# A change to a kernel

A Trainium2 kernel in raw Bass. Each change is traced through the code before it is run; then its result is given, and at the end why.

## The inputs

From the reference program:

~~~python
kernel_name = 'mk_lm_tower_d1_tok_ids1024_r4_2e9097'
~~~

The reference program's inputs, by name, type and shape:

~~~text
x: int32 [8, 512]
L0_tok_freqs: float32 [18]
L0_tok_W: float32 [256, 36]
L0_tok_b: float32 [256]
L0_tok_pad_embed: float32 [256]
L0_attn_w_qkv: float32 [768, 256]
L0_attn_w_out: float32 [256, 256]
L0_ffn_W_fc: float32 [1024, 256]
L0_ffn_ln_w: float32 [1024]
L0_ffn_ln_b: float32 [1024]
L0_ffn_W_proj: float32 [256, 1024]
~~~

## The kernel

This version passes the check below. Parts that the changes do not touch are left out, as marked.

~~~python
import concourse.bass as bass
from concourse import mybir
from contextlib import ExitStack
F32 = mybir.dt.float32
BF16 = mybir.dt.bfloat16
F16 = mybir.dt.float16
I32 = mybir.dt.int32
ALU = mybir.AluOpType
ACT = mybir.ActivationFunctionType
AX = mybir.AxisListType
P = 128
NSEQ, TILES = 8, 4
SEQ = TILES * P
D, HID = 256, 1024
HEADS, HD = 16, 16
GROUPS, GH = 4, 4
KD = D // P
HC = HID // P
NFREQ = 18
FEAT = 2 * NFREQ + 2
NT = NSEQ * TILES
TICKS = 11
SLOTS = 6
ROWS = SLOTS * HD
MROWS = 3
LOOP = (2, 6)
LN_EPS = 1e-5
EPS = 1e-6
TWO_PI = 6.283185307179586
MAGIC = 1.5 * 2.0 ** 23
NEG = -1.0e30
PI_A = round(TWO_PI * 2 ** 9) / 2 ** 9
PI_B = round((TWO_PI - PI_A) * 2 ** 27) / 2 ** 27
PI_C = TWO_PI - PI_A - PI_B
MAX_CHUNKS = [(0, 0, 4), (1, 0, 2), (1, 2, 2)] + [(2, h, 1) for h in range(GH)] + [(3, h, 1) for h in range(GH)]
SCORE_CHUNKS = [(0, h, 1) for h in range(GH)] + [(1, h, 1) for h in range(GH)] + [(2, 0, 2), (2, 2, 2), (3, 0, 4)]
LAST_CHUNK = [3, 7, 9, 10]
P_OFF = [0, 4 * SEQ, 4 * SEQ + 4 * 384, 4 * SEQ + 4 * 384 + 4 * 256]
P_LEN = 4 * (512 + 384 + 256 + 128)
ZT_TICK = {0: 0, 1: 1, 2: 2, 3: 3, 5: 4, 6: 5, 7: 6, 8: 7}
BANK_ORDER = ([(0, n) for n in ("down0", "attn", "attnT0", "attnT1", "proj0", "proj1")]
              + [(1, n) for n in ("down1", "attn", "gamma", "xT0", "xT1")]
              + [(2, n) for n in ("attn", "bias")]
              + [(3, n) for n in ("zT0", "zT1", "zT2", "zT3", "attn", "zT4", "zT5", "zT6", "zT7")])
def within(s, lo, hi):
    return lo <= s <= hi if isinstance(s, int) else lo < hi
def at_most(n, most):
    return min(n, most) if isinstance(n, int) else n
def bank_present(s, g, name):
    if name in ("gamma", "bias"):
        return s == 0
    if name == "attn":
        return (1 <= s <= NSEQ) if g == 0 else (0 <= s < NSEQ)
    if name.startswith("down"):
        return 2 <= s <= NSEQ + 1
    return 1 <= s <= NSEQ
def bank_use(s, g, name):
    at = s if isinstance(s, int) else LOOP[0]
    n = sum(bank_present(x, gg, nm) for x in range(at) for gg, nm in BANK_ORDER)
    n += sum(bank_present(at, gg, nm) for gg, nm in BANK_ORDER[:BANK_ORDER.index((g, name))])
    if isinstance(s, int):
        return n
    each = sum(bank_present(LOOP[0], gg, nm) for gg, nm in BANK_ORDER)
    return s * each + (n - LOOP[0] * each)
def score_fill(s, g):
    if isinstance(s, int):
        return TICKS * min(max(4 * s + g, 0), NT) + 2 * TILES * min(max(s - 1 + (g > 2), 0), NSEQ)
    return (TICKS * 4 + 2 * TILES) * s + (TICKS * g + 2 * TILES * (-1 + (g > 2)))
def score_fill_at(s, g):
    return score_fill(s, g) + (2 * TILES if g == 2 and within(s, 1, NSEQ) else 0)
def layer_program(nc, x, freqs, tokw, tokb, tokpad, wqkv, wout, wfc, wproj, lnw, lnw_row, lnb,
                  rope_cos, rope_sin, ident_d, ident_d_b, tri_d, out):
    with ExitStack() as ctx:
        def sb(name, shape, dt):
            return ctx.enter_context(nc.sbuf_tensor(name, shape, dt))
        def pb(name):
            return ctx.enter_context(nc.psum_tensor(name, [P, 512], F32))
        def sem(name):
            return ctx.enter_context(nc.semaphore(name))
        feat_scr = nc.dram_tensor("feat_scr", [NSEQ, TILES, FEAT, P], F32, kind="Internal").ap()
        part_scr = nc.dram_tensor("part_scr", [NSEQ, 3, 4, P, SEQ], BF16, kind="Internal").ap()
        v_scr = nc.dram_tensor("v_scr", [NSEQ, P, TILES, HEADS, 2 * HD], F32, kind="Internal").ap()
        resid = sb("resid", [P, NSEQ, TILES, D], F32)
# ... lines 84 to 88 left out
        parts = [sb(f"parts{i}", [P, 4, SEQ], BF16) for i in range(3)]
# ... lines 90 to 97 left out
        w_tok = sb("w_tok", [P, D], F32)
        feat_cur = sb("feat_cur", [P, 2, P], F32)
        cos_t = sb("cos_t", [P, TILES, 2, 64], F32)
        sin_t = sb("sin_t", [P, TILES, 2, 64], F32)
        ident = sb("ident", [P, P], F32)
        ident_b = sb("ident_b", [P, P], BF16)
        tri = sb("tri", [P, P], BF16)
        xn = sb("xn", [P, D], F32)
        xn_t = sb("xn_t", [P, D], F32)
# ... lines 107 to 109 left out
        rest = sb("rest", [P, 512], F32)
# ... lines 111 to 123 left out
        st1, mv1, ve1, rs1 = sb("st1", [P, 6], F32), sb("mv1", [P, 2], F32), sb("ve1", [P, 1], F32), sb("rs1", [P, 1], F32)
# ... lines 125 to 144 left out
        pv_bank = pb("pv_bank")
        tile_bank = pb("tile_bank")
        qk_bank = pb("qk_bank")
# ... lines 148 to 152 left out
        dve_passed, pe_passed, pool_passed, sp_passed = sem("dve_passed"), sem("pe_passed"), sem("pool_passed"), sem("sp_passed")
        down_ready, prologue_set = sem("down_ready"), sem("prologue_set")
        feat_in = [sem(f"feat_in{g}") for g in range(4)]
        embedded, resid_kept, ln1_hop = sem("embedded"), sem("resid_kept"), sem("ln1_hop")
        ln1_var, ln1_rstd, ln1_done = sem("ln1_var"), sem("ln1_rstd"), sem("ln1_done")
        xnT_ps, xnT_sb, qk_ps, v_ps, v_kept = sem("xnT_ps"), sem("xnT_sb"), sem("qk_ps"), sem("v_ps"), sem("v_kept")
        rope_terms, rope_done, qkT_ps = sem("rope_terms"), sem("rope_done"), sem("qkT_ps")
        part_a, rest_done, part_b, part_c = sem("part_a"), sem("rest_done"), sem("part_b"), sem("part_c")
# ... lines 161 to 164 left out
        max_split, maxT_ps, maxT_sb = sem("max_split"), sem("maxT_ps"), sem("maxT_sb")
# ... lines 166 to 174 left out
        def wait(eng, s, n):
            if not isinstance(n, int) or n > 0:
                eng.wait_ge(s, n)
        def apart(eng, passed):
            eng.sem_inc(passed, 1)
        def walk(eng, step):
            for s in range(-2, LOOP[0]):
                for g in range(4):
                    step(s, g)
            with eng.Fori(LOOP[0], LOOP[1]) as s:
                for g in range(4):
                    step(s, g)
            for s in range(LOOP[1], NSEQ + 2):
                for g in range(4):
                    step(s, g)
        def max_group(s, g, lead):
            return (s, g + lead) if g + lead < 4 else (s + 1, g + lead - 4)
        block = ctx.enter_context(nc.Block())
        @block.sync
        def _(sp):
            sp.dma_start(xi[:, :], x).then_inc(x_in, 16)
            sp.dma_start(freq_sb[:, :], freqs).then_inc(x_in, 16)
            sp.dma_start(ident[:, :], ident_d).then_inc(w3_in, 16)
            sp.wait_ge(prologue_set, 1)
            sp.dma_start(w_tok[0:2 * NFREQ, :], tokw).then_inc(w3_in, 16)
            sp.dma_start(w_tok[2 * NFREQ:2 * NFREQ + 1, :], tokb).then_inc(w3_in, 16)
            sp.dma_start(w_tok[2 * NFREQ + 1:FEAT, :], tokpad).then_inc(w3_in, 16)
            sp.dma_start(ident_b[:, :], ident_d_b).then_inc(w3_in, 16)
            sp.dma_start(tri[:, :], tri_d).then_inc(w3_in, 16)
            sp.wait_ge(featT_sb, NT // 4)
            sp.wait_ge(thresholds, 1)
            sp.dma_start(feat_scr.rearrange("s t f p -> f (s t) p"),
                         feat_t.rearrange("f (j p) -> f j p", p=P)).then_inc(feat_out, 16)
            sp.wait_ge(feat_out, 16)
            def step(s, g):
                T = 4 * s + g
                if within(s, -2, NSEQ - 3):
                    wait(sp, embedded, T + 7)
                    sp.dma_start(feat_cur[0:FEAT, g % 2, :], feat_scr[s + 2, g]).then_inc(feat_in[g], 16)
                if g == 0 and within(s, -1, NSEQ - 2):
                    sp.wait_ge(part_c, 4 * (s + 2))
                    for i in range(3):
                        sp.dma_start(part_scr[s + 1, i].rearrange("c r t -> r c t"), parts[i][:, :, :]).then_inc(parts_out, 16)
                    sp.dma_start(v_scr[s + 1], v_stage[:, :, :, :]).then_inc(parts_out, 16)
                q, r = (s, 3) if g == 0 else (s + 1, g - 1)
                if within(q, 0, NSEQ - 1):
                    sp.wait_ge(parts_out, 64 * (q + 1))
                    apart(sp, sp_passed)
                    if within(q, 1, NSEQ):
                        sp.wait_ge(score_full, score_fill(s, g))
                    half = slice((r % 2) * 64, (r % 2) * 64 + 64)
                    for side, pack in ((0, q_pack), (2, k_pack)):
                        src = part_scr[q, :, side + r // 2, half, :].rearrange("i (d h) t -> i d (h t)", h=GH)
                        if side == 0:
                            views = [(0, 48, src[0:3]), (48, 80, src[0:2]), (80, 96, src[0:1])]
                        else:
                            views = [(0, 48, src[0:1].broadcast_to([3, HD, GH * SEQ])),
                                     (48, 80, src[1:2].broadcast_to([2, HD, GH * SEQ])), (80, 96, src[2:3])]
                        for a, b, view in views:
                            sp.dma_start(pack[a:b, r, :], view).then_inc(packs_in[r], 16)
                mq, mr = max_group(s, g, 1)
                if within(mq, 0, NSEQ - 1):
                    sp.wait_ge(maxT_sb, T + 2)
                    sp.dma_start(q_pack[ROWS:ROWS + MROWS, mr, :], max_rows[:, :]).then_inc(rows_in[mr], 16)
                if within(q, 0, NSEQ - 1):
                    if within(q, 1, NSEQ):
                        sp.wait_ge(pv_done, 4 * T)
                    sp.dma_start(v_cur[:, r, :, :, :], v_scr[q, :, :, r * GH:(r + 1) * GH, :]).then_inc(v_in[r], 16)
                if g < 2 and within(s, 2, NSEQ + 1):
                    sp.wait_ge(bank_read, bank_use(s, g, f"down{g}") + 1)
                    sp.dma_start(out[s - 2, 2 * g:2 * g + 2].rearrange("t p d -> p t d"), out_sb[:, g, :, :]).then_inc(stored[g], 16)
            walk(sp, step)
            for i in range(2):
                sp.wait_ge(stored[i], 16 * NSEQ)
        @block.gpsimd
        def _(pool):
            pool.memset(m_half[:, :], -0.5).then_inc(consts_set, 1)
            pool.memset(ones[:, :], 1.0).then_inc(consts_set, 1)
            pool.wait_ge(consts_set, 2)
            def pow_half(dst, src, var, rstd, n):
                pool.wait_ge(var, n)
                pool.tensor_tensor(dst, src, m_half[:, 0:dst.shape[1]], ALU.pow).then_inc(rstd, 1)
            def diagonal(s, g, kt, T):
                pool.wait_ge(score_read, score_fill_at(s, g) + LAST_CHUNK[kt] + 1)
                apart(pool, pool_passed)
                n = P * (TILES - kt)
                v = probs[:, P_OFF[kt]:P_OFF[kt] + GH * n].rearrange("p (h q) -> p h q", h=GH)[:, :, 0:P]
                pool.affine_select(out=v, in_=v, compare_op=ALU.is_ge, fill=0.0, base=0,
                                   pattern=[[0, GH], [1, P]], channel_multiplier=-1).then_inc(diag_done, 1)
            def step(s, g):
                T = 4 * s + g
                n = T + 9
                tile, score = within(s, -2, NSEQ - 3), within(s, 0, NSEQ - 1)
                if within(s if g else s - 1, 0, NSEQ - 1):
                    ps_, pg = (s, g - 1) if g else (s - 1, 3)
                    diagonal(ps_, pg, 3, T - 1)
                if g == 1 and within(s, 1, NSEQ):
                    pow_half(rs2[:, :], ve2[:, :], ln2_var, ln2_rstd, s)
                if g == 2 and within(s, 1, NSEQ):
                    pow_half(rs3[:, :], ve3[:, :], ln3_var, ln3_rstd, s)
                if tile:
                    pow_half(rs1[:, :], ve1[:, :], ln1_var, ln1_rstd, n)
                if score:
                    diagonal(s, g, 0, T)
                if tile:
                    pool.wait_ge(rope_terms, n)
                    wait(pool, qkT_ps, n - 1)
                    pool.tensor_tensor(roped[:, :], rope_a[:, :], rope_b[:, :], ALU.add).then_inc(rope_done, 1)
                if score:
                    diagonal(s, g, 1, T)
                if g == 1 and within(s, 1, NSEQ):
                    pool.wait_ge(ln2_done, 4 * s)
                    if isinstance(s, int) and s == 1:
                        pool.wait_ge(bank_read, bank_use(0, 2, "bias") + 1)
                    r4 = resid[:, s - 1, :, :]
                    pool.tensor_tensor(r4, r4, bias_row[:, :].unsqueeze(1).broadcast_to([P, TILES, D]), ALU.add).then_inc(biased, 1)
                if score:
                    diagonal(s, g, 2, T)
                if tile:
                    pool.wait_ge(part_b, n)
                    pool.tensor_tensor(parts[2][:, :, g * P:(g + 1) * P], rest[:, :].rearrange("p (c t) -> p c t", c=4),
                                       parts[1][:, :, g * P:(g + 1) * P], ALU.subtract).then_inc(part_c, 1)
            walk(pool, step)
        @block.scalar
        def _(act):
            act.dma_start(w_qkv[:, :, :], wqkv.rearrange("(c p) n -> p c n", p=P)).then_inc(weights_in, 16)
# ... lines 301 to 314 left out
            def exp_chunk(s, g, i, T):
                kt, h, nh = SCORE_CHUNKS[i]
                n = P * (TILES - kt)
                fill = score_fill_at(s, g) + i
                act.wait_ge(score_full, fill + 1)
                if i in (0, 4, 8, 10):
                    wait(act, pv_done, 4 * (T - 1) + kt + 1)
                a = P_OFF[kt] + h * n
                act.activation(probs[:, a:a + nh * n], score_bank[(g + i) % 2][:, 0:nh * n], ACT.Exp).then_inc(score_read, 1)
            def step(s, g):
                T = 4 * s + g
                n = T + 9
                tile, score, outp = within(s, -2, NSEQ - 3), within(s, 0, NSEQ - 1), within(s, 1, NSEQ)
                mq, mr = max_group(s, g, 1)
                if g == 2 and outp:
                    for b in range(2 * TILES):
                        fill = score_fill(s, g) + b
                        act.wait_ge(score_full, fill + 1)
                        act.activation(gelu[:, b // 2, (b % 2) * 512:(b % 2) * 512 + 512],
                                       score_bank[b % 2][:, :], ACT.Gelu).then_inc(score_read, 1)
                for t in range(TICKS):
                    if score:
                        exp_chunk(s, g, t, T)
                    if t == 1 and within(mq, 0, NSEQ - 1):
                        act.wait_ge(maxT_ps, T + 2)
                        if within(mq if mr else mq - 1, 0, NSEQ):
                            act.wait_ge(rows_in[(mr - 1) % 4], 16 * ((mq if mr else mq - 1) + 1))
                        act.activation(max_rows[:, :], qk_bank[0:3 * GH * TILES, 0:P // 2].bitcast(BF16), ACT.Copy).then_inc(maxT_sb, 1)
                    if t == 2 and tile:
                        act.wait_ge(embedded, n)
                        act.activation(resid[:, s + 2, g, :], tile_bank[:, 0:D], ACT.Copy).then_inc(resid_kept, 1)
                    if t == 3 and within(s if g else s - 1, 0, NSEQ - 1):
                        act.wait_ge(pv_done, 4 * T)
                        act.activation(o_sb[:, :], pv_bank[:, :], ACT.Copy).then_inc(o_kept, 1)
                    if t == 4 and tile:
                        act.wait_ge(xnT_ps, n)
                        act.activation(xn_t[:, :], tile_bank[:, D:2 * D], ACT.Copy).then_inc(xnT_sb, 1)
                    if g == 0 and t in (6, 7) and outp:
                        act.wait_ge(bank_full, bank_use(s, g, f"attnT{t - 6}") + 1)
                        act.activation(attn_t[:, t - 6, :], out_bank[:, :], ACT.Copy).then_inc(bank_read, 1)
                    if g == 1 and t in (6, 8) and outp:
                        i = (t - 6) // 2
                        act.wait_ge(bank_full, bank_use(s, g, f"xT{i}") + 1)
                        act.activation(x_hi[:, 2 * i:2 * i + 2, :, :].rearrange("p a c n -> p (a c n)"), out_bank[:, :], ACT.Copy).then_inc(x_hi_done, 1)
                    if t == 7 and tile:
                        act.wait_ge(v_ps, n)
                        if g == 0:
                            wait(act, parts_out, 64 * (s + 2))
                        act.activation(v_stage[:, g, :, 0:HD], tile_bank[:, 0:D].rearrange("p (h e) -> p h e", e=HD), ACT.Copy).then_inc(v_kept, 1)
                    if g == 3 and t in ZT_TICK and outp:
                        c = ZT_TICK[t]
                        act.wait_ge(bank_full, bank_use(s, g, f"zT{c}") + 1)
                        wait(act, y_lo_done, HC * (s - 1) + c)
                        act.activation(y_sb[:, :], out_bank[:, :], ACT.Copy, scale=lnw_s[:, c:c + 1]).then_inc(bank_read, 1)
                    if t == 9 and tile:
                        act.wait_ge(qkT_ps, n)
                        act.activation(parts[0][:, :, g * P:(g + 1) * P], tile_bank[:, :].rearrange("p (c t) -> p c t", c=4), ACT.Copy).then_inc(part_a, 1)
            walk(act, step)
        @block.vector
        def _(dve):
            def hop(sm, n, instruction):
                instruction.then_inc(sm, 1)
                dve.wait_ge(sm, n)
            def maximum_chunk(s, g, i, T):
                block_, h, nh = MAX_CHUNKS[i]
                n = P * (block_ + 1)
                use = TICKS * (T + 2) + i
                dve.wait_ge(max_full, use + 1)
                dve.tensor_reduce(out=neg_max[:, h:h + nh, block_], in_=max_bank[(g + i) % 2][:, 0:nh * n].rearrange("p (h k) -> p h k", h=nh),
                                  axis=AX.X, op=ALU.max, negate=True).then_inc(max_read, 1)
            def step(s, g):
                T = 4 * s + g
                n = T + 9
                tile, outp = within(s, -2, NSEQ - 3), within(s, 1, NSEQ)
                if within(s if g else s - 1, -2, NSEQ - 3):
                    m = n - 1
                    pg = (g - 1) % 4
                    dve.wait_ge(part_a, m)
                    wait(dve, part_c, m - 1)
                    hop(rest_done, m, dve.tensor_tensor(rest[:, :].rearrange("p (c t) -> p c t", c=4), tile_bank[:, :].rearrange("p (c t) -> p c t", c=4),
                                                        parts[0][:, :, pg * P:(pg + 1) * P], ALU.subtract))
                    dve.tensor_copy(parts[1][:, :, pg * P:(pg + 1) * P], rest[:, :].rearrange("p (c t) -> p c t", c=4)).then_inc(part_b, 1)
                mq, mr = max_group(s, g, 1)
                if within(mq, 0, NSEQ - 1):
                    k = 3 * (T + 1)
                    dve.wait_ge(max_read, TICKS * (T + 2))
                    wait(dve, maxT_ps, T + 1)
                    hop(max_hop, k + 1, dve.tensor_copy(max_parts[:, 0, :, :], neg_max[:, :, :]))
                    hop(max_hop, k + 2, dve.tensor_tensor(max_rest[:, :, :], neg_max[:, :, :], max_parts[:, 0, :, :], ALU.subtract))
                    hop(max_hop, k + 3, dve.tensor_copy(max_parts[:, 1, :, :], max_rest[:, :, :]))
                    dve.tensor_tensor(max_parts[:, 2, :, :], max_rest[:, :, :], max_parts[:, 1, :, :], ALU.subtract).then_inc(max_split, 1)
                xq, _ = max_group(s, g, 2)
                maxi = within(xq, 0, NSEQ - 1)
                start = 0
                if g == 2 and outp:
# ... lines 410 to 425 left out
                for t in range(TICKS):
                    if maxi and start + t < TICKS:
                        maximum_chunk(s, g, start + t, T)
                    if t == 2 and tile:
                        dve.wait_ge(resid_kept, n)
                        k = 2 * (n - 1)
                        apart(dve, dve_passed)
                        hop(ln1_hop, k + 1, dve.bn_stats(st1[:, :], resid[:, s + 2, g, :]))
                        apart(dve, dve_passed)
                        hop(ln1_hop, k + 2, dve.bn_aggr(mv1[:, :], st1[:, :]))
                        dve.tensor_scalar(ve1[:, :], mv1[:, 1:2], LN_EPS, None, ALU.add).then_inc(ln1_var, 1)
                    if g == 0 and t == 0 and within(s, 2, NSEQ + 1) or g == 1 and t == 1 and within(s, 2, NSEQ + 1):
                        dve.wait_ge(bank_full, bank_use(s, g, f"down{g}") + 1)
                        dve.wait_ge(biased, s - 1)
                        if within(s, 3, NSEQ + 2):
                            dve.wait_ge(stored[g], 16 * (s - 2))
                        dve.scalar_tensor_tensor(out_sb[:, g, :, :], out_bank[:, :].rearrange("p (t d) -> p t d", t=2), w_max[:, :],
                                                 resid[:, s - 2, 2 * g:2 * g + 2, :], ALU.mult, ALU.add).then_inc(bank_read, 1)
                    if t == 3 and tile:
                        dve.wait_ge(ln1_rstd, n)
                        wait(dve, xnT_ps, n - 1)
                        dve.tensor_scalar(xn[:, :], resid[:, s + 2, g, :], mv1[:, 0:1], rs1[:, :], ALU.subtract, ALU.mult).then_inc(ln1_done, 1)
                    if t == 5 and within(s if g else s - 1, 0, NSEQ - 1):
                        pg = (g - 1) % 4
                        dve.wait_ge(bank_full, bank_use(s, g, "attn") + 1)
# ... lines 451 to 478 left out
                        dve.wait_ge(x_hi_done, 2 * (s - 1) + i + 1)
                        dve.tensor_tensor(x_lo[:, 2 * i:2 * i + 2, :, :].rearrange("p a c n -> p (a c n)"), out_bank[:, :],
                                          x_hi[:, 2 * i:2 * i + 2, :, :].rearrange("p a c n -> p (a c n)"), ALU.subtract).then_inc(bank_read, 1)
                    if t == 6 and tile:
                        dve.wait_ge(qk_ps, n)
                        wait(dve, rope_done, n - 1)
                        if isinstance(n, int) and n == 1:
# ... lines 486 to 525 left out
            def angles():
                k = [0]
                def th(instruction):
                    k[0] += 1
                    hop(trig_hop, k[0], instruction)
                A, t1, kk, kh, kl, rr = trig
                dve.wait_ge(x_in, 32)
                th(dve.tensor_copy(xf[:, :], xi[:, :]))
                dve.tensor_scalar(feat[:, :, 2 * NFREQ], xf[:, :], 0.5, None, ALU.is_gt)
                dve.tensor_scalar(feat[:, :, 2 * NFREQ + 1], xf[:, :], 0.5, None, ALU.is_lt)
                th(dve.tensor_scalar(x2pi[:, :], xf[:, :], 1.0, TWO_PI, ALU.max, ALU.mult))
                th(dve.tensor_tensor(A, x2pi[:, :].unsqueeze(2).broadcast_to([P, NT, NFREQ]),
                                     freq_sb[:, :].unsqueeze(1).broadcast_to([P, NT, NFREQ]), ALU.mult))
                th(dve.tensor_scalar(t1, A, 1.0 / TWO_PI, None, ALU.mult))
                th(dve.tensor_scalar(kk, t1, MAGIC, MAGIC, ALU.add, ALU.subtract))
                th(dve.tensor_scalar(kh, kk, MAGIC * 2048, MAGIC * 2048, ALU.add, ALU.subtract))
                th(dve.tensor_tensor(kl, kk, kh, ALU.subtract))
                th(dve.scalar_tensor_tensor(rr, kh, -PI_A, A, ALU.mult, ALU.add))
                th(dve.scalar_tensor_tensor(A, kl, -PI_A, rr, ALU.mult, ALU.add))
                th(dve.scalar_tensor_tensor(rr, kh, -PI_B, A, ALU.mult, ALU.add))
                th(dve.scalar_tensor_tensor(A, kl, -PI_B, rr, ALU.mult, ALU.add))
                th(dve.scalar_tensor_tensor(rr, kk, -PI_C, A, ALU.mult, ALU.add))
                th(dve.tensor_scalar(t1, rr, 1.0 / TWO_PI, None, ALU.mult))
                th(dve.tensor_scalar(kk, t1, MAGIC, MAGIC, ALU.add, ALU.subtract))
                th(dve.scalar_tensor_tensor(t1, kk, -TWO_PI, rr, ALU.mult, ALU.add))
                dve.tensor_scalar(A, t1, 3.1415925, -3.1415925, ALU.min, ALU.max).then_inc(trig_ready, 1)
                dve.scalar_tensor_tensor(rr, t1, -1.0, t1, ALU.mult, ALU.max).then_inc(trig_ready, 1)
                dve.wait_ge(sines, 2)
                f36 = feat[:, :, 0:2 * NFREQ]
                dve.tensor_tensor(f36, f36, feat[:, :, 2 * NFREQ].unsqueeze(2).broadcast_to([P, NT, 2 * NFREQ]), ALU.mult).then_inc(feat_ready, 1)
# ... lines 556 to 558 left out
            dve.memset(k_pack[ROWS:ROWS + MROWS, :, :], 1.0)
            dve.memset(v_stage[:, :, :, HD:2 * HD], 1.0).then_inc(thresholds, 1)
            angles()
            walk(dve, step)
        @block.tensor
        def _(pe):
            pe.wait_ge(w3_in, 16 * 6)
# ... lines 566 to 571 left out
            def bank(s, g, name):
                use = bank_use(s, g, name)
                wait(pe, bank_read, use)
                return use
            def maximum_chunk(s, g, i, T):
                block_, h, nh = MAX_CHUNKS[i]
                q, r = max_group(s, g, 2)
                n = P * (block_ + 1)
                use = TICKS * (T + 2) + i
                if i == 0:
                    pe.wait_ge(packs_in[r], 96 * (q + 1))
                    pe.wait_ge(thresholds, 2)
                wait(pe, max_read, use - 1)
                dst = max_bank[(g + i) % 2]
                for j in range(nh):
                    o = (h + j) * SEQ
                    pe.matmul(dst[:, j * n:(j + 1) * n], q_pack[0:ROWS, r, o + block_ * P:o + (block_ + 1) * P],
                              k_pack[0:ROWS, r, o:o + n], start=True, stop=False)
                    last = pe.matmul(dst[:, (j + 1) * n - P:(j + 1) * n], ident_b[:, :], tri[:, :], start=False, stop=True)
                last.then_inc(max_full, 1)
            def score_chunk(s, g, i, T):
                kt, h, nh = SCORE_CHUNKS[i]
                n = P * (TILES - kt)
                if i == 0:
                    pe.wait_ge(rows_in[g], 16 * (s + 1))
                wait(pe, score_read, score_fill_at(s, g) + i - 1)
                dst = score_bank[(g + i) % 2]
                for j in range(nh):
                    o = (h + j) * SEQ + kt * P
                    last = pe.matmul(dst[:, j * n:(j + 1) * n], k_pack[:, g, o:o + P], q_pack[:, g, o:o + n], start=True, stop=True)
                last.then_inc(score_full, 1)
            def values(s, g, kt, T):
                pe.wait_ge(diag_done, 4 * T + kt + 1)
                if kt == 0:
                    pe.wait_ge(v_in[g], 16 * (s + 1))
                    wait(pe, o_kept, T)
                n = P * (TILES - kt)
                for h in range(GH):
                    last = pe.matmul(pv_bank[32 * h:32 * h + 32, kt * P:SEQ], v_cur[:, g, kt, h, :],
                                     probs[:, P_OFF[kt] + h * n:P_OFF[kt] + (h + 1) * n], start=(kt == 0), stop=(kt == 3))
                last.then_inc(pv_done, 1)
# ... lines 613 to 625 left out
            def down_pair(s, g):
                use = bank(s, g, f"down{g}")
                pe.wait_ge(y_lo_done, HC * (s - 1))
                for j in range(2):
                    u = 2 * g + j
                    k = 0
                    for c in range(HC):
                        for y_part in (y_hi, y_lo):
                            last = pe.matmul(out_bank[:, j * D:(j + 1) * D], y_part[:, c, u * P:(u + 1) * P], w_down[:, c, :], start=(k == 0), stop=(k == 2 * HC - 1))
                            k += 1
                last.then_inc(bank_full, 1)
            def step(s, g):
                T = 4 * s + g
                n = T + 9
                tile, score, outp = within(s, -2, NSEQ - 3), within(s, 0, NSEQ - 1), within(s, 1, NSEQ)
                mq, mr = max_group(s, g, 1)
                xq, _ = max_group(s, g, 2)
                maxi = within(xq, 0, NSEQ - 1)
                ps_, pg = (s, g - 1) if g else (s - 1, 3)
                before = within(ps_, 0, NSEQ - 1)
# ... lines 646 to 652 left out
                for t in range(TICKS):
# ... lines 654 to 660 left out
                        values(ps_, pg, 3, T - 1)
                    if g == 0 and t == 0 and within(s, 2, NSEQ + 1) or g == 1 and t == 1 and within(s, 2, NSEQ + 1):
                        down_pair(s, g)
                    if t == 1 and within(mq, 0, NSEQ - 1):
                        pe.wait_ge(max_split, T + 2)
                        wait(pe, rope_terms, at_most(T + 8, NT))
                        apart(pe, pe_passed)
                        pe.transpose(qk_bank[0:3 * GH * TILES, 0:P // 2].bitcast(BF16), max_parts[:, :, :, :].rearrange("p a h t -> p (a h t)"), ident_b[:, :]).then_inc(maxT_ps, 1)
                    if t == 1 and tile:
                        pe.wait_ge(feat_in[g], 16 * (s + 3))
                        wait(pe, rest_done, n - 1)
                        pe.matmul(tile_bank[:, 0:D], feat_cur[:, g % 2, :], w_tok[:, :], start=True, stop=True).then_inc(embedded, 1)
                    if t == 4 and tile:
                        pe.wait_ge(ln1_done, n)
                        for c in range(KD):
                            last = pe.transpose(tile_bank[:, D + c * P:D + (c + 1) * P], xn[:, c * P:(c + 1) * P], ident[:, :])
                        last.then_inc(xnT_ps, 1)
                    if t == 4 and before:
                        pe.wait_ge(o_kept, T)
                        bank(s, g, "attn")
                        for u in range(TILES):
                            last = pe.transpose(out_bank[:, u * P:(u + 1) * P], o_sb[:, u * P:(u + 1) * P], ident[:, :])
                        last.then_inc(bank_full, 1)
                    if t == 6 and tile:
                        pe.wait_ge(xnT_sb, n)
                        if isinstance(n, int) and n == 1:
                            pe.wait_ge(weights_in, 16 * 9)
                        if within(mq, 0, NSEQ - 1):
                            pe.wait_ge(maxT_sb, T + 2)
                        for c in range(KD):
                            last = pe.matmul(qk_bank[:, :], xn_t[:, c * P:(c + 1) * P], w_qkv[:, c, 0:2 * D], start=(c == 0), stop=(c == KD - 1))
                        last.then_inc(qk_ps, 1)
                    if t == 7 and tile:
                        for c in range(KD):
                            last = pe.matmul(tile_bank[:, 0:D], xn_t[:, c * P:(c + 1) * P], w_qkv[:, c, 2 * D:3 * D], start=(c == 0), stop=(c == KD - 1))
                        last.then_inc(v_ps, 1)
# ... lines 697 to 728 left out
                        for u in range(TILES):
                            last = pe.transpose(out_bank[:, u * P:(u + 1) * P], gelu[:, u, c * P:(c + 1) * P], ident[:, :])
                        last.then_inc(bank_full, 1)
                    if t == 9 and tile:
                        pe.wait_ge(rope_done, n)
                        pe.wait_ge(v_kept, n)
                        for c in range(4):
# ... lines 736 to 745 left out
                    for c in range(HC):
                        last = pe.matmul(out_bank[:, 0:D], lnb_wide[:, c, :], wproj_f[:, c, :], start=(c == 0), stop=(c == HC - 1))
                    last.then_inc(bank_full, 1)
            walk(pe, step)
INPUTS = ["x", "freqs", "tokw", "tokb", "tokpad", "wqkv", "wout", "wfc", "wproj", "lnw", "lnw_row", "lnb",
          "rope_cos", "rope_sin", "ident", "ident_b", "tri"]
def kernel(x, L0_tok_freqs, L0_tok_W, L0_tok_b, L0_tok_pad_embed, L0_attn_w_qkv, L0_attn_w_out,
# ... lines 753 to 767 left out
    def table(a, b):
        one = np.repeat(np.concatenate([a, b], axis=1), GH, axis=1)
        both = np.stack([one / np.float32(HD ** 0.5), one], axis=1)
        return lay(both.reshape(TILES, P, 2, 64).transpose(1, 0, 2, 3))
# ... lines 772 to 779 left out
    args = [nc.dram_tensor(f"in_{k}", arrays[k].shape, mybir.dt.from_np(arrays[k].dtype), kind="ExternalInput").ap() for k in INPUTS]
    out = nc.dram_tensor("out", (NSEQ, TILES, P, D), F32, kind="ExternalOutput").ap()
# ... lines 782 to 785 left out
~~~

## The check

Each version is built for the chip and then run in the instruction-level simulator with its race detector on. The run must end, and the outputs must be finite and agree with the reference within bounds. A version can fail by a data race, a semaphore race, a deadlock, NaN or inf, wrong values, a read of memory that it has not written, or a refusal by the build. The simulator fills memory that was never written with NaN and refuses most reads of bytes that still belong to an earlier tile.

## Change 1, to the kernel above

~~~diff
--- before.py
+++ after.py
@@ -23,7 +23,7 @@
 SLOTS = 6
 ROWS = SLOTS * HD
 MROWS = 3
-LOOP = (2, 6)
+LOOP = (2, 5)
 LN_EPS = 1e-5
 EPS = 1e-6
 TWO_PI = 6.283185307179586
@@ -44,6 +44,8 @@
               + [(3, n) for n in ("zT0", "zT1", "zT2", "zT3", "attn", "zT4", "zT5", "zT6", "zT7")])
 def within(s, lo, hi):
     return lo <= s <= hi if isinstance(s, int) else lo < hi
+def early(s):
+    return isinstance(s, int) and s < 0
 def at_most(n, most):
     return min(n, most) if isinstance(n, int) else n
 def bank_present(s, g, name):
@@ -187,7 +189,9 @@
             for s in range(LOOP[1], NSEQ + 2):
                 for g in range(4):
                     step(s, g)
-        def max_group(s, g, lead):
+        def embed_bank(s, g):
+            return pv_bank if early(s if g else s - 1) else qk_bank
+        def ahead(s, g, lead):
             return (s, g + lead) if g + lead < 4 else (s + 1, g + lead - 4)
         block = ctx.enter_context(nc.Block())
         @block.sync
@@ -208,9 +212,10 @@
             sp.wait_ge(feat_out, 16)
             def step(s, g):
                 T = 4 * s + g
-                if within(s, -2, NSEQ - 3):
-                    wait(sp, embedded, T + 7)
-                    sp.dma_start(feat_cur[0:FEAT, g % 2, :], feat_scr[s + 2, g]).then_inc(feat_in[g], 16)
+                fs, fg = ahead(s, g, 2)
+                if within(fs, -2, NSEQ - 3):
+                    sp.wait_ge(embedded, T + 9)
+                    sp.dma_start(feat_cur[0:FEAT, g % 2, :], feat_scr[fs + 2, fg]).then_inc(feat_in[fg], 16)
                 if g == 0 and within(s, -1, NSEQ - 2):
                     sp.wait_ge(part_c, 4 * (s + 2))
                     for i in range(3):
@@ -232,7 +237,7 @@
                                      (48, 80, src[1:2].broadcast_to([2, HD, GH * SEQ])), (80, 96, src[2:3])]
                         for a, b, view in views:
                             sp.dma_start(pack[a:b, r, :], view).then_inc(packs_in[r], 16)
-                mq, mr = max_group(s, g, 1)
+                mq, mr = ahead(s, g, 1)
                 if within(mq, 0, NSEQ - 1):
                     sp.wait_ge(maxT_sb, T + 2)
                     sp.dma_start(q_pack[ROWS:ROWS + MROWS, mr, :], max_rows[:, :]).then_inc(rows_in[mr], 16)
@@ -243,6 +248,8 @@
                 if g < 2 and within(s, 2, NSEQ + 1):
                     sp.wait_ge(bank_read, bank_use(s, g, f"down{g}") + 1)
                     sp.dma_start(out[s - 2, 2 * g:2 * g + 2].rearrange("t p d -> p t d"), out_sb[:, g, :, :]).then_inc(stored[g], 16)
+            for i in range(2):
+                sp.dma_start(feat_cur[0:FEAT, i, :], feat_scr[0, i]).then_inc(feat_in[i], 16)
             walk(sp, step)
             for i in range(2):
                 sp.wait_ge(stored[i], 16 * NSEQ)
@@ -265,6 +272,7 @@
                 T = 4 * s + g
                 n = T + 9
                 tile, score = within(s, -2, NSEQ - 3), within(s, 0, NSEQ - 1)
+                nxt = within(ahead(s, g, 1)[0], -2, NSEQ - 3)
                 if within(s if g else s - 1, 0, NSEQ - 1):
                     ps_, pg = (s, g - 1) if g else (s - 1, 3)
                     diagonal(ps_, pg, 3, T - 1)
@@ -272,14 +280,16 @@
                     pow_half(rs2[:, :], ve2[:, :], ln2_var, ln2_rstd, s)
                 if g == 2 and within(s, 1, NSEQ):
                     pow_half(rs3[:, :], ve3[:, :], ln3_var, ln3_rstd, s)
-                if tile:
-                    pow_half(rs1[:, :], ve1[:, :], ln1_var, ln1_rstd, n)
+                if early(s) and nxt:
+                    pow_half(rs1[:, :], ve1[:, :], ln1_var, ln1_rstd, n + 1)
                 if score:
                     diagonal(s, g, 0, T)
                 if tile:
                     pool.wait_ge(rope_terms, n)
                     wait(pool, qkT_ps, n - 1)
                     pool.tensor_tensor(roped[:, :], rope_a[:, :], rope_b[:, :], ALU.add).then_inc(rope_done, 1)
+                if not early(s) and nxt:
+                    pow_half(rs1[:, :], ve1[:, :], ln1_var, ln1_rstd, n + 1)
                 if score:
                     diagonal(s, g, 1, T)
                 if g == 1 and within(s, 1, NSEQ):
@@ -288,12 +298,13 @@
                         pool.wait_ge(bank_read, bank_use(0, 2, "bias") + 1)
                     r4 = resid[:, s - 1, :, :]
                     pool.tensor_tensor(r4, r4, bias_row[:, :].unsqueeze(1).broadcast_to([P, TILES, D]), ALU.add).then_inc(biased, 1)
-                if score:
-                    diagonal(s, g, 2, T)
                 if tile:
                     pool.wait_ge(part_b, n)
                     pool.tensor_tensor(parts[2][:, :, g * P:(g + 1) * P], rest[:, :].rearrange("p (c t) -> p c t", c=4),
                                        parts[1][:, :, g * P:(g + 1) * P], ALU.subtract).then_inc(part_c, 1)
+                if score:
+                    diagonal(s, g, 2, T)
+            pow_half(rs1[:, :], ve1[:, :], ln1_var, ln1_rstd, 1)
             walk(pool, step)
         @block.scalar
         def _(act):
@@ -321,11 +332,15 @@
                     wait(act, pv_done, 4 * (T - 1) + kt + 1)
                 a = P_OFF[kt] + h * n
                 act.activation(probs[:, a:a + nh * n], score_bank[(g + i) % 2][:, 0:nh * n], ACT.Exp).then_inc(score_read, 1)
+            def keep_residual(s, g, n):
+                act.wait_ge(embedded, n)
+                act.activation(resid[:, s + 2, g, :], embed_bank(s, g)[:, 0:D], ACT.Copy).then_inc(resid_kept, 1)
             def step(s, g):
                 T = 4 * s + g
                 n = T + 9
                 tile, score, outp = within(s, -2, NSEQ - 3), within(s, 0, NSEQ - 1), within(s, 1, NSEQ)
-                mq, mr = max_group(s, g, 1)
+                nxt = within(ahead(s, g, 1)[0], -2, NSEQ - 3)
+                mq, mr = ahead(s, g, 1)
                 if g == 2 and outp:
                     for b in range(2 * TILES):
                         fill = score_fill(s, g) + b
@@ -335,20 +350,19 @@
                 for t in range(TICKS):
                     if score:
                         exp_chunk(s, g, t, T)
-                    if t == 1 and within(mq, 0, NSEQ - 1):
+                    if t == 1 and tile:
+                        act.wait_ge(xnT_ps, n)
+                        act.activation(xn_t[:, :], qk_bank[:, D:2 * D], ACT.Copy).then_inc(xnT_sb, 1)
+                    if t == 2 and within(mq, 0, NSEQ - 1):
                         act.wait_ge(maxT_ps, T + 2)
                         if within(mq if mr else mq - 1, 0, NSEQ):
                             act.wait_ge(rows_in[(mr - 1) % 4], 16 * ((mq if mr else mq - 1) + 1))
                         act.activation(max_rows[:, :], qk_bank[0:3 * GH * TILES, 0:P // 2].bitcast(BF16), ACT.Copy).then_inc(maxT_sb, 1)
-                    if t == 2 and tile:
-                        act.wait_ge(embedded, n)
-                        act.activation(resid[:, s + 2, g, :], tile_bank[:, 0:D], ACT.Copy).then_inc(resid_kept, 1)
+                    if t == (2 if early(s) else 6) and nxt:
+                        keep_residual(*ahead(s, g, 1), n + 1)
                     if t == 3 and within(s if g else s - 1, 0, NSEQ - 1):
                         act.wait_ge(pv_done, 4 * T)
                         act.activation(o_sb[:, :], pv_bank[:, :], ACT.Copy).then_inc(o_kept, 1)
-                    if t == 4 and tile:
-                        act.wait_ge(xnT_ps, n)
-                        act.activation(xn_t[:, :], tile_bank[:, D:2 * D], ACT.Copy).then_inc(xnT_sb, 1)
                     if g == 0 and t in (6, 7) and outp:
                         act.wait_ge(bank_full, bank_use(s, g, f"attnT{t - 6}") + 1)
                         act.activation(attn_t[:, t - 6, :], out_bank[:, :], ACT.Copy).then_inc(bank_read, 1)
@@ -356,7 +370,7 @@
                         i = (t - 6) // 2
                         act.wait_ge(bank_full, bank_use(s, g, f"xT{i}") + 1)
                         act.activation(x_hi[:, 2 * i:2 * i + 2, :, :].rearrange("p a c n -> p (a c n)"), out_bank[:, :], ACT.Copy).then_inc(x_hi_done, 1)
-                    if t == 7 and tile:
+                    if t == 5 and tile:
                         act.wait_ge(v_ps, n)
                         if g == 0:
                             wait(act, parts_out, 64 * (s + 2))
@@ -366,9 +380,10 @@
                         act.wait_ge(bank_full, bank_use(s, g, f"zT{c}") + 1)
                         wait(act, y_lo_done, HC * (s - 1) + c)
                         act.activation(y_sb[:, :], out_bank[:, :], ACT.Copy, scale=lnw_s[:, c:c + 1]).then_inc(bank_read, 1)
-                    if t == 9 and tile:
+                    if t == 7 and tile:
                         act.wait_ge(qkT_ps, n)
                         act.activation(parts[0][:, :, g * P:(g + 1) * P], tile_bank[:, :].rearrange("p (c t) -> p c t", c=4), ACT.Copy).then_inc(part_a, 1)
+            keep_residual(-2, 0, 1)
             walk(act, step)
         @block.vector
         def _(dve):
@@ -382,19 +397,24 @@
                 dve.wait_ge(max_full, use + 1)
                 dve.tensor_reduce(out=neg_max[:, h:h + nh, block_], in_=max_bank[(g + i) % 2][:, 0:nh * n].rearrange("p (h k) -> p h k", h=nh),
                                   axis=AX.X, op=ALU.max, negate=True).then_inc(max_read, 1)
+            def norm1_variance(s, g, n):
+                dve.wait_ge(resid_kept, n)
+                k = 2 * (n - 1)
+                apart(dve, dve_passed)
+                hop(ln1_hop, k + 1, dve.bn_stats(st1[:, :], resid[:, s + 2, g, :]))
+                apart(dve, dve_passed)
+                hop(ln1_hop, k + 2, dve.bn_aggr(mv1[:, :], st1[:, :]))
+                dve.tensor_scalar(ve1[:, :], mv1[:, 1:2], LN_EPS, None, ALU.add).then_inc(ln1_var, 1)
+            def norm1(s, g, n):
+                dve.wait_ge(ln1_rstd, n)
+                wait(dve, xnT_ps, n - 1)
+                dve.tensor_scalar(xn[:, :], resid[:, s + 2, g, :], mv1[:, 0:1], rs1[:, :], ALU.subtract, ALU.mult).then_inc(ln1_done, 1)
             def step(s, g):
                 T = 4 * s + g
                 n = T + 9
                 tile, outp = within(s, -2, NSEQ - 3), within(s, 1, NSEQ)
-                if within(s if g else s - 1, -2, NSEQ - 3):
-                    m = n - 1
-                    pg = (g - 1) % 4
-                    dve.wait_ge(part_a, m)
-                    wait(dve, part_c, m - 1)
-                    hop(rest_done, m, dve.tensor_tensor(rest[:, :].rearrange("p (c t) -> p c t", c=4), tile_bank[:, :].rearrange("p (c t) -> p c t", c=4),
-                                                        parts[0][:, :, pg * P:(pg + 1) * P], ALU.subtract))
-                    dve.tensor_copy(parts[1][:, :, pg * P:(pg + 1) * P], rest[:, :].rearrange("p (c t) -> p c t", c=4)).then_inc(part_b, 1)
-                mq, mr = max_group(s, g, 1)
+                nxt = within(ahead(s, g, 1)[0], -2, NSEQ - 3)
+                mq, mr = ahead(s, g, 1)
                 if within(mq, 0, NSEQ - 1):
                     k = 3 * (T + 1)
                     dve.wait_ge(max_read, TICKS * (T + 2))
@@ -403,7 +423,7 @@
                     hop(max_hop, k + 2, dve.tensor_tensor(max_rest[:, :, :], neg_max[:, :, :], max_parts[:, 0, :, :], ALU.subtract))
                     hop(max_hop, k + 3, dve.tensor_copy(max_parts[:, 1, :, :], max_rest[:, :, :]))
                     dve.tensor_tensor(max_parts[:, 2, :, :], max_rest[:, :, :], max_parts[:, 1, :, :], ALU.subtract).then_inc(max_split, 1)
-                xq, _ = max_group(s, g, 2)
+                xq, _ = ahead(s, g, 2)
                 maxi = within(xq, 0, NSEQ - 1)
                 start = 0
                 if g == 2 and outp:
@@ -426,14 +446,8 @@
                 for t in range(TICKS):
                     if maxi and start + t < TICKS:
                         maximum_chunk(s, g, start + t, T)
-                    if t == 2 and tile:
-                        dve.wait_ge(resid_kept, n)
-                        k = 2 * (n - 1)
-                        apart(dve, dve_passed)
-                        hop(ln1_hop, k + 1, dve.bn_stats(st1[:, :], resid[:, s + 2, g, :]))
-                        apart(dve, dve_passed)
-                        hop(ln1_hop, k + 2, dve.bn_aggr(mv1[:, :], st1[:, :]))
-                        dve.tensor_scalar(ve1[:, :], mv1[:, 1:2], LN_EPS, None, ALU.add).then_inc(ln1_var, 1)
+                    if t == (2 if early(s) else 7) and nxt:
+                        norm1_variance(*ahead(s, g, 1), n + 1)
                     if g == 0 and t == 0 and within(s, 2, NSEQ + 1) or g == 1 and t == 1 and within(s, 2, NSEQ + 1):
                         dve.wait_ge(bank_full, bank_use(s, g, f"down{g}") + 1)
                         dve.wait_ge(biased, s - 1)
@@ -441,10 +455,14 @@
                             dve.wait_ge(stored[g], 16 * (s - 2))
                         dve.scalar_tensor_tensor(out_sb[:, g, :, :], out_bank[:, :].rearrange("p (t d) -> p t d", t=2), w_max[:, :],
                                                  resid[:, s - 2, 2 * g:2 * g + 2, :], ALU.mult, ALU.add).then_inc(bank_read, 1)
-                    if t == 3 and tile:
-                        dve.wait_ge(ln1_rstd, n)
-                        wait(dve, xnT_ps, n - 1)
-                        dve.tensor_scalar(xn[:, :], resid[:, s + 2, g, :], mv1[:, 0:1], rs1[:, :], ALU.subtract, ALU.mult).then_inc(ln1_done, 1)
+                    if t == (5 if early(s) else 9) and nxt:
+                        norm1(*ahead(s, g, 1), n + 1)
+                    if t == 8 and tile:
+                        dve.wait_ge(part_a, n)
+                        wait(dve, part_c, n - 1)
+                        hop(rest_done, n, dve.tensor_tensor(rest[:, :].rearrange("p (c t) -> p c t", c=4), tile_bank[:, :].rearrange("p (c t) -> p c t", c=4),
+                                                            parts[0][:, :, g * P:(g + 1) * P], ALU.subtract))
+                        dve.tensor_copy(parts[1][:, :, g * P:(g + 1) * P], rest[:, :].rearrange("p (c t) -> p c t", c=4)).then_inc(part_b, 1)
                     if t == 5 and within(s if g else s - 1, 0, NSEQ - 1):
                         pg = (g - 1) % 4
                         dve.wait_ge(bank_full, bank_use(s, g, "attn") + 1)
@@ -479,7 +497,7 @@
                         dve.wait_ge(x_hi_done, 2 * (s - 1) + i + 1)
                         dve.tensor_tensor(x_lo[:, 2 * i:2 * i + 2, :, :].rearrange("p a c n -> p (a c n)"), out_bank[:, :],
                                           x_hi[:, 2 * i:2 * i + 2, :, :].rearrange("p a c n -> p (a c n)"), ALU.subtract).then_inc(bank_read, 1)
-                    if t == 6 and tile:
+                    if t == 4 and tile:
                         dve.wait_ge(qk_ps, n)
                         wait(dve, rope_done, n - 1)
                         if isinstance(n, int) and n == 1:
@@ -559,6 +577,8 @@
             dve.memset(k_pack[ROWS:ROWS + MROWS, :, :], 1.0)
             dve.memset(v_stage[:, :, :, HD:2 * HD], 1.0).then_inc(thresholds, 1)
             angles()
+            norm1_variance(-2, 0, 1)
+            norm1(-2, 0, 1)
             walk(dve, step)
         @block.tensor
         def _(pe):
@@ -575,7 +595,7 @@
                 return use
             def maximum_chunk(s, g, i, T):
                 block_, h, nh = MAX_CHUNKS[i]
-                q, r = max_group(s, g, 2)
+                q, r = ahead(s, g, 2)
                 n = P * (block_ + 1)
                 use = TICKS * (T + 2) + i
                 if i == 0:
@@ -634,12 +654,20 @@
                             last = pe.matmul(out_bank[:, j * D:(j + 1) * D], y_part[:, c, u * P:(u + 1) * P], w_down[:, c, :], start=(k == 0), stop=(k == 2 * HC - 1))
                             k += 1
                 last.then_inc(bank_full, 1)
+            def embed(s, g, n):
+                pe.wait_ge(feat_in[g], 16 * (s + 3))
+                if embed_bank(s, g) is qk_bank:
+                    pe.wait_ge(rope_terms, n - 1)
+                else:
+                    wait(pe, resid_kept, n - 1)
+                pe.matmul(embed_bank(s, g)[:, 0:D], feat_cur[:, g % 2, :], w_tok[:, :], start=True, stop=True).then_inc(embedded, 1)
             def step(s, g):
                 T = 4 * s + g
                 n = T + 9
                 tile, score, outp = within(s, -2, NSEQ - 3), within(s, 0, NSEQ - 1), within(s, 1, NSEQ)
-                mq, mr = max_group(s, g, 1)
-                xq, _ = max_group(s, g, 2)
+                nxt = within(ahead(s, g, 1)[0], -2, NSEQ - 3)
+                mq, mr = ahead(s, g, 1)
+                xq, _ = ahead(s, g, 2)
                 maxi = within(xq, 0, NSEQ - 1)
                 ps_, pg = (s, g - 1) if g else (s - 1, 3)
                 before = within(ps_, 0, NSEQ - 1)
@@ -661,27 +689,28 @@
                         values(ps_, pg, 3, T - 1)
                     if g == 0 and t == 0 and within(s, 2, NSEQ + 1) or g == 1 and t == 1 and within(s, 2, NSEQ + 1):
                         down_pair(s, g)
-                    if t == 1 and within(mq, 0, NSEQ - 1):
+                    if t == 1 and tile:
+                        pe.wait_ge(ln1_done, n)
+                        wait(pe, rope_terms, n - 1)
+                        for c in range(KD):
+                            last = pe.transpose(qk_bank[:, D + c * P:D + (c + 1) * P], xn[:, c * P:(c + 1) * P], ident[:, :])
+                        last.then_inc(xnT_ps, 1)
+                    if t == 2 and within(mq, 0, NSEQ - 1):
+                        if tile:
+                            pe.wait_ge(xnT_sb, n)
                         pe.wait_ge(max_split, T + 2)
                         wait(pe, rope_terms, at_most(T + 8, NT))
                         apart(pe, pe_passed)
                         pe.transpose(qk_bank[0:3 * GH * TILES, 0:P // 2].bitcast(BF16), max_parts[:, :, :, :].rearrange("p a h t -> p (a h t)"), ident_b[:, :]).then_inc(maxT_ps, 1)
-                    if t == 1 and tile:
-                        pe.wait_ge(feat_in[g], 16 * (s + 3))
-                        wait(pe, rest_done, n - 1)
-                        pe.matmul(tile_bank[:, 0:D], feat_cur[:, g % 2, :], w_tok[:, :], start=True, stop=True).then_inc(embedded, 1)
-                    if t == 4 and tile:
-                        pe.wait_ge(ln1_done, n)
-                        for c in range(KD):
-                            last = pe.transpose(tile_bank[:, D + c * P:D + (c + 1) * P], xn[:, c * P:(c + 1) * P], ident[:, :])
-                        last.then_inc(xnT_ps, 1)
+                    if t == (1 if early(s) else 6) and nxt:
+                        embed(*ahead(s, g, 1), n + 1)
                     if t == 4 and before:
                         pe.wait_ge(o_kept, T)
                         bank(s, g, "attn")
                         for u in range(TILES):
                             last = pe.transpose(out_bank[:, u * P:(u + 1) * P], o_sb[:, u * P:(u + 1) * P], ident[:, :])
                         last.then_inc(bank_full, 1)
-                    if t == 6 and tile:
+                    if t == 3 and tile:
                         pe.wait_ge(xnT_sb, n)
                         if isinstance(n, int) and n == 1:
                             pe.wait_ge(weights_in, 16 * 9)
@@ -690,7 +719,8 @@
                         for c in range(KD):
                             last = pe.matmul(qk_bank[:, :], xn_t[:, c * P:(c + 1) * P], w_qkv[:, c, 0:2 * D], start=(c == 0), stop=(c == KD - 1))
                         last.then_inc(qk_ps, 1)
-                    if t == 7 and tile:
+                    if t == 4 and tile:
+                        wait(pe, rest_done, n - 1)
                         for c in range(KD):
                             last = pe.matmul(tile_bank[:, 0:D], xn_t[:, c * P:(c + 1) * P], w_qkv[:, c, 2 * D:3 * D], start=(c == 0), stop=(c == KD - 1))
                         last.then_inc(v_ps, 1)
@@ -729,7 +759,7 @@
                         for u in range(TILES):
                             last = pe.transpose(out_bank[:, u * P:(u + 1) * P], gelu[:, u, c * P:(c + 1) * P], ident[:, :])
                         last.then_inc(bank_full, 1)
-                    if t == 9 and tile:
+                    if t == 7 and tile:
                         pe.wait_ge(rope_done, n)
                         pe.wait_ge(v_kept, n)
                         for c in range(4):
@@ -746,6 +776,7 @@
                     for c in range(HC):
                         last = pe.matmul(out_bank[:, 0:D], lnb_wide[:, c, :], wproj_f[:, c, :], start=(c == 0), stop=(c == HC - 1))
                     last.then_inc(bank_full, 1)
+            embed(-2, 0, 1)
             walk(pe, step)
 INPUTS = ["x", "freqs", "tokw", "tokb", "tokpad", "wqkv", "wout", "wfc", "wproj", "lnw", "lnw_row", "lnb",
           "rope_cos", "rope_sin", "ident", "ident_b", "tri"]
~~~

### Trace

1. The hunks, in order.
   - `LOOP` goes from (2, 6) to (2, 5), and `early(s)` is new.
   - `max_group` becomes `ahead`, and `embed_bank` picks `pv_bank` or `qk_bank`.
   - SP: feature DMAs run two tiles ahead, with two issued before `walk`; they touch `feat_cur` and `feat_in`.
   - Pool: `pow_half` for `rs1` works on tile n+1, one call precedes `walk`, and `part_c` moves before the `diagonal` of kt 2.
   - ACT: `keep_residual` runs one tile ahead (tick 2 or 6), `xn_t` is read from `qk_bank` at tick 1, max rows move to tick 2, v to 5, `parts[0]` to 7.
   - DVE: `norm1_variance` and `norm1` run one tile ahead, `rest` moves from the next step to tick 8, rope from tick 6 to 4.
   - PE: `embed` runs one tile ahead, the xn transpose goes to `qk_bank` at tick 1, max transpose 2, qk 3, v 4, qkT 7.

2. Loop bounds. With symbolic s, `within` returns True, so `nxt` and the SP lookahead must hold for s = 2, 3, 4. The farthest, `ahead(4, 3, 2)`, is (5, 1), within -2..5. With the old bound, s = 5, g = 3 would have reached 6; now s = 5 is a Python int and `nxt` is False at (5, 3). `at_most(T + 8, NT)` in the loop peaks at 27, below 32. `bank_use` counts whole steps for an int s, so unrolling s = 5 keeps its numbers.

3. Feature buffers. The first DMAs fill slots 0 and 1 and raise `feat_in[0]` and `feat_in[1]` to 16. `embed(-2, 0, 1)` waits 16 * (-2 + 3) = 16. At T = -8, SP waits `embedded` >= 1 before it loads tile 3 into slot 0. At T = 8, `embedded` >= 17 precedes tile 19, of the same parity as 17. At (5, 1), T = 21, it waits 30 and loads tile 32; (5, 2) loads nothing. The same `feat_in` index returns four tiles later, behind the embeds, so increments of two DMAs do not mix.

4. Which bank does each embed use? Step (-1, 3) embeds (0, 0): `early(0 - 1)` is True, so `pv_bank`. Step (0, 0) embeds (0, 1): `early(0)` is False, so `qk_bank`. Symbolic s gives `qk_bank`. PE and ACT call the same function with the same arguments, and the wait branch in `embed` follows the same test.

5. `pv_bank` against attention. Could `values(0, 0, 0)` overwrite the residual before ACT copies it? `wait(pe, o_kept, 0)` emits nothing. But PE at (0, 0) tick 1 waits `ln1_done` >= 9, which DVE raises after `resid_kept` >= 9, raised by that ACT copy. `values` for kt 0 also needs `diag_done` 1, raised after score chunk 3, so it comes past tick 1. Among the embeds, `wait(pe, resid_kept, n - 1)` separates overwrite from read.

6. `qk_bank` over a middle step, n = 17, T = 8. Residual 17 was embedded in the step before; ACT copied it, raising `resid_kept` 17, then `ln1_done` 17. PE tick 1 waits `ln1_done` 17 and `rope_terms` 16, then writes columns 256..511. ACT reads them at its tick 1. The max transpose waits `xnT_sb` 17; ACT reads it; qk at tick 3 waits `xnT_sb` 17 and `maxT_sb` 10. DVE reads qk, raising `rope_terms` 17, and `embed(..., 18)` waits exactly that. Every change of engine on this bank has a wait, which matters because the Trainium skill says that two engines in one bank and quadrant collide. The matmuls start with `start=True`, so bits cleared by transposes do no harm.

7. The old entry to `tile_bank` was the embed with `rest_done`. Now v is first: `wait(pe, rest_done, n - 1)` at tick 4. The qkT write waits `v_kept` n, ACT reads under `qkT_ps`, DVE reads under `part_a`, then `rest_done` n. `rest_done` still comes after ACT's read. `rest` itself waits `part_c` n-1 before overwriting, and Pool reads it under `part_b`.

8. Norm scratch. Is `mv1` rewritten while tile n still needs it? DVE runs `norm1` n before `norm1_variance` n+1: early steps at tick 5 then tick 2 of the next; later steps at 9 then 7 of the next. `rs1` n+1 follows `ln1_var` n+1, after `norm1` n on DVE. `ve1` is rewritten after `ln1_rstd` n was awaited. `xn` waits `xnT_ps` n before n+1. Before `walk`: variance 1, Pool power 1, `norm1` 1, with `ln1_hop` values 1 and 2; step (-2, 0) continues with 3 and 4. The hops and both `apart` lines moved along.

9. Waiting cycle, early step (-2, 0), n = 1: PE tick 1 transposes after `ln1_done` 1, then embeds tile 2 after `resid_kept` 1. ACT reads xnT, then residual 2. DVE tick 2 forms variance 2; Pool powers it before the rope add; DVE tick 4 needs `qk_ps` from PE tick 3, tick 5 needs `ln1_rstd` 2. PE tick 7 needs `rope_done` 1 and `v_kept` 1 (ACT tick 5). No loop.

10. Waiting cycle, later step. PE tick 6 needs `rope_terms` n (DVE 4), itself needing `qk_ps` (PE 3). ACT 6 copies, DVE 7 takes the variance, Pool's power after the rope add, DVE 9 `norm1`. Pool reaches that power through `diagonal` 0, which needs score chunk 3 only. DVE 8 needs `part_a` from ACT 7, which needs PE 7, which needs the rope add, before the power. Pool's `part_c` then precedes `diagonal` kt 2, whose chunk 9 does not feed `part_b`. `diagonal` 1 needs chunk 7; ACT issues it before `part_a`. No backward edge appears.

11. `parts_out` at ACT tick 5, g = 0: SP issues those DMAs at the start of step (s, 0), after `part_c` 4 * (s + 2), equal to n-1 = 4s + 8, finished by the former step. SP's prior stops, `embedded` n and `maxT_sb` among them, are met in earlier steps. ACT's later `parts[0]` write stays behind that wait, and DVE and Pool follow through `part_a`.

12. Pool also waits `ln2_var` and `ln3_var` ahead of the rope add, now needed at PE tick 7 instead of 9. The lines raising them are left out, as are most of `kernel`, `step` and `up_chunk`. xT0, read at ACT tick 6 of g = 1, suggests `ln2_var` is earlier; ln3 cannot be tested.

13. Tail. At (6, 0) no tile exists; the max transpose waits `rope_terms` min(32, NT) = 32, and the tile's qk reads are over. SP's `part_c` wait of 32 at s = 6 matches tile 32, produced at (5, 3).

14. Startup memory: `w_tok` lies behind the same `prologue_set` and `w3_in` waits. `embed` waits for DMAs issued after `featT_sb` and `feat_out`.

15. Weighing: no printed line leaves an access unordered. The riskiest new access is the residual in `qk_bank`, closed by `pe.wait_ge(rope_terms, n - 1)` and `pe.wait_ge(ln1_done, n)`. What remains is a possible cycle through unprinted normalisation ticks. The forecast is a pass.

Verdict before the run: it passes the check (chance of passing: 82 in 100).

### Result

The version passed the check.

## Why change 1 passed

A near version failed with a data race:

~~~text
PsumBankConflict: PSUM bank conflict (core 0): Activation READ(qk_bank) and the earlier PE WRITE(qk_bank) both use PSUM bank 6, partitions 0-31, and nothing orders them: the earlier instruction is PE instruction #157 and engine Activation is only synchronized with PE instructions through #156.
Prior Instruction I-5363 :  PE Matmult out=[dt.bfloat16@qk_bank_set:[[1024, 48], [1, 128]]] in=[dt.bfloat16@ident_b_set:[[128, 128], [1, 128]], dt.bfloat16@max_parts_set:[[48, 128], [1, 48]]] start_tensor_calc=True stop_tensor_calc=True is_transpose=True tile_size=(128, 64) tile_position=(0, 0)  update:S[maxT_ps]++1
[cut]
~~~

From that version to this one:

~~~diff
--- before.py
+++ after.py
@@ -354,5 +354,5 @@
                         act.wait_ge(xnT_ps, n)
                         act.activation(xn_t[:, :], qk_bank[:, D:2 * D], ACT.Copy).then_inc(xnT_sb, 1)
-                    if t == 1 and within(mq, 0, NSEQ - 1):
+                    if t == 2 and within(mq, 0, NSEQ - 1):
                         act.wait_ge(maxT_ps, T + 2)
                         if within(mq if mr else mq - 1, 0, NSEQ):
@@ -696,5 +696,7 @@
                             last = pe.transpose(qk_bank[:, D + c * P:D + (c + 1) * P], xn[:, c * P:(c + 1) * P], ident[:, :])
                         last.then_inc(xnT_ps, 1)
-                    if t == 1 and within(mq, 0, NSEQ - 1):
+                    if t == 2 and within(mq, 0, NSEQ - 1):
+                        if tile:
+                            pe.wait_ge(xnT_sb, n)
                         pe.wait_ge(max_split, T + 2)
                         wait(pe, rope_terms, at_most(T + 8, NT))
~~~

The riskiest place is `qk_bank` at the start of a tile step. It now holds the transposed `xn` in columns 256 to 511, which ACT copies into `xn_t`, and the max transpose writes the same bank on PE right after. Different columns do not help: the PSUM page of the Trainium skill says two engines in one bank and quadrant collide, and the checker's message applies the same rule to bank 6, partitions 0-31.

The line that keeps it right is `pe.wait_ge(xnT_sb, n)` under `if tile:` before the max transpose. ACT raises `xnT_sb` on completing the copy, so PE writes only after ACT has read. ACT's read of the max rows then waits `maxT_ps`.

The near version lacked that wait and ran both at tick 1. Its message names a PE transpose of `max_parts` into `qk_bank`, incrementing `maxT_ps`, and an ACT read of `qk_bank` synchronized only through the PE instruction before it. By elimination that read is the `xn_t` copy, which waits `xnT_ps` and so knows only the preceding transposes; the printed part of the message does not show the reading instruction, but the max-row read waits `maxT_ps`, and the residual copy waits `embedded` from a matmul that PE issues after the max transpose. The other two differing lines move the max work to tick 2 on both engines; no run shows the wait alone.

The trace in hindsight. The forecast was right. Step 6 decided it: it names `xnT_sb` 17 between ACT's read and the max transpose, the very wait the near version lacked. Step 15 instead picks the residual in `qk_bank` as riskiest and cites `rope_terms` and `ln1_done`; those lines are needed, but the near version's message concerns the max transpose.

No ordering argument in step 6 is false. Step 12 is wrong to call most of `step` left out, since SP's, Pool's and ACT's are printed whole, and the `up_chunk` it names appears in no printed line. Recounted: with T = 8, n = 17, `maxT_sb` is 10; at T = 21 the wait `T + 9` is 30; the loop's largest T is 19, so `at_most(T + 8, NT)` peaks at 27.

Step 12 rested on left-out lines; the run's end settles its doubt about `ln2_var` and `ln3_var` and the possible cycle for the simulator. On a chip this is not run.

To carry over. When a change moves a second engine's read into a PSUM bank that PE also writes for another purpose, check that PE's next write to that bank waits for that read, even where the columns are disjoint.
